# A change to a kernel

A Trainium2 kernel in raw Bass. Each change is traced through the code before it is run; then its result is given, and at the end why.

## The inputs

From the reference program:

~~~python
kernel_name = 'mk_seq_preln_d1_jaxref_r8_549cf1'
_drawn_inputs = setup_inputs
def setup_inputs(seed: int=0):
    np.random.seed(seed)
    _w = jnp.asarray
    def _L0_attn_setup():
        import jax, jax.numpy as jnp
        import numpy as np
        EPS = 1e-05
        HEADS = 16
        DIM_HEAD = 64
        SCALE = DIM_HEAD ** (-0.5)
        def _layernorm(x, g, b):
            mu = jnp.mean(x, axis=-1, keepdims=True)
            var = jnp.var(x, axis=-1, keepdims=True)
            return (x - mu) * jax.lax.rsqrt(var + EPS) * g + b
        key = jax.random.key(seed)
        ks = jax.random.split(key, 4)
        b, n, dim = (2, 256, 128)
        inner = HEADS * DIM_HEAD
        x = jax.random.normal(ks[0], (b, n, dim), dtype=jnp.float32)
        Wq = jax.random.normal(ks[1], (dim, inner), dtype=jnp.float32) * dim ** (-0.5)
        Wkv = jax.random.normal(ks[2], (dim, 2 * DIM_HEAD), dtype=jnp.float32) * dim ** (-0.5)
        Wo = jax.random.normal(ks[3], (inner, dim), dtype=jnp.float32) * inner ** (-0.5)
        return {'x': x, 'ln1_g': jnp.ones((dim,), jnp.float32), 'ln1_b': jnp.zeros((dim,), jnp.float32), 'Wq': Wq, 'Wkv': Wkv, 'Wo': Wo, 'ln2_g': jnp.ones((dim,), jnp.float32), 'ln2_b': jnp.zeros((dim,), jnp.float32)}
    _L0_attn_in = _L0_attn_setup()
    def _L0_ffn_setup():
        import jax, jax.numpy as jnp
        import numpy as np
        H = 128
        F = 512
        E = 8
        TOP_K = 2
        B, S = (1, 256)
        key = jax.random.key(seed)
        k0, k1, k2, k3 = jax.random.split(key, 4)
        hidden_states = jax.random.normal(k0, (B, S, H), dtype=jnp.float32)
        gate_w = jax.random.normal(k1, (E, H), dtype=jnp.float32) * 0.02
        gate_up_w = jax.random.normal(k2, (E, 2 * F, H), dtype=jnp.float32) * 0.02
        down_w = jax.random.normal(k3, (E, H, F), dtype=jnp.float32) * 0.02
        return {'hidden_states': hidden_states, 'gate_w': gate_w, 'gate_up_w': gate_up_w, 'down_w': down_w}
    _L0_ffn_in = _L0_ffn_setup()
    _d = {'L0_attn_x': _L0_attn_in['x'], 'L0_attn_ln1_g': _L0_attn_in['ln1_g'], 'L0_attn_ln1_b': _L0_attn_in['ln1_b'], 'L0_attn_Wq': _L0_attn_in['Wq'], 'L0_attn_Wkv': _L0_attn_in['Wkv'], 'L0_attn_Wo': _L0_attn_in['Wo'], 'L0_attn_ln2_g': _L0_attn_in['ln2_g'], 'L0_attn_ln2_b': _L0_attn_in['ln2_b'], 'L0_ffn_gate_w': _L0_ffn_in['gate_w'], 'L0_ffn_gate_up_w': _L0_ffn_in['gate_up_w'], 'L0_ffn_down_w': _L0_ffn_in['down_w']}
    _x0 = _d['L0_attn_x']
    _d['L0_attn_x'] = jax.random.normal(jax.random.fold_in(jax.random.key(seed), 1), (4, 512, 128), dtype=_x0.dtype)
    del _x0
    return _d
def setup_inputs(seed=0):
    import zlib
    import numpy as np
    out = dict(_drawn_inputs(seed))
    spreads = {'L0_attn_ln1_g': (1.0, 0.2),
     'L0_attn_ln1_b': (0.0, 0.1),
     'L0_attn_ln2_g': (1.0, 0.2),
     'L0_attn_ln2_b': (0.0, 0.1)}
    factors = {'L0_ffn_gate_w': 8.0, 'L0_ffn_gate_up_w': 8.0, 'L0_ffn_down_w': 8.0}
    for name, (base, spread) in spreads.items():
        noise = np.random.default_rng([zlib.crc32(name.encode()), seed]).standard_normal(out[name].shape)
        drawn = base * np.exp(spread * noise) if base else spread * noise
        out[name] = jnp.asarray(drawn.astype(out[name].dtype))
    for name, factor in factors.items():
        out[name] = (out[name] * factor).astype(out[name].dtype)
    return out
~~~

## The kernel

This version passes the check below. Parts that the changes do not touch are left out, as marked.

~~~python
from contextlib import ExitStack
import concourse.bass as bass
from concourse import mybir
F32 = mybir.dt.float32
F32R = mybir.dt.float32r
U32 = mybir.dt.uint32
ALU = mybir.AluOpType
ACT = mybir.ActivationFunctionType
AX_X = mybir.AxisListType.X
P = 128
HEADS = 16
DH = 64
EPS = 1e-5
UH = 8
UP = UH // 2
JT = 4
TOP_K = 2
Q_SLOTS = 10
SUM_SLOTS = 6
RAW_SLOTS = 5
SPREAD = 32
LOW_ROW = 32
def attention_schedule(units):
    slots, lead = UH * JT, MAX_LEAD
    placed = []
    def place(slot, order, kind, u, a):
        placed.append((slot, order, (kind, u, a)))
    for n, kind in enumerate(IN_STEPS):
        place(FIRST_V_AT if kind in ("V", "VC") else -1000 + n, 4, kind, 0, 0)
        for b in range(1, units // 2):
            place(2 * slots * (b - 1) + IN_AT[n] + (LATER if b == 1 else 0), 4, kind, b, 0)
    for b in range(units // 2 - 1):
        at, lag = (AFTER_AT, 2) if b < units // 2 - 2 else (LATE_AFTER_AT, 0.25)
        for n, kind in enumerate(AFTER_STEPS):
            place(2 * slots * (b + 1) + at[n], 4, kind, b, 0)
        for n in range(TOP_K * JT if b < units // 2 - 2 else EARLY_SENDS):
            place(2 * slots * (b + 1) + at[AFTER_STEPS.index("PLACE")] + lag * n, 4.5, "SEND", b, n)
    for pair in range(units * UP):
        u, p = divmod(pair, UP)
        at = (-30, -11, *FIRST_Q_AT)[pair] if pair < 4 else 8 * pair - 19 - lead
        place(at, 3, "Q", u, p)
        place(at + 1, 3, "QHI", u, p)
        place(-8 if pair == 1 else at + 1, 4, "QLO", u, p)
        for jt in range(JT):
            place(8 * pair + PV_AT[jt], 2, "PV", u, p * JT + jt)
        place(8 * pair + PV_AT[-1] + 1, 1, "RAW", u, p)
    for n in range(units * slots):
        u, a = divmod(n, slots)
        place(n, 0, "EXP", u, a)
        place(n - 15 if n < 12 else (n - 12) // 2 if n < 32 else n - 16 - lead, 1, "MAX", u, a)
    for n, (head, _) in enumerate(shifts(units)):
        place(FIRST_SHIFT_AT[n] if n < 2 else JT * head - lead + 1, 3, "SHIFT", n, 0)
    for u in range(units):
        after = slots * (u + 1)
        if u < units - 1:
            place(after + SUM_AT[0], 5, "SUM", u, 0)
            place(after + SUM_AT[1], 5, "SUM", u, 1)
            for n, kind in enumerate(RECIP_STEPS):
# ... lines 59 to 65 stand in the diff
            for n, (kind, a) in enumerate(LAST_STEPS):
                place(after + LAST_SUM_AT[1] + 1, 9 + n, kind, u, a)
    return [step for _, _, step in sorted(placed, key=lambda entry: entry[:2])]
MAX_LEAD = 6
IN_STEPS = ("STAT0", "APPLY0", "XT", "XL", "K", "KL", "V", "VC")
IN_AT = (5, 13, 17, 17, 21, 22, 25, 26)
# ... lines 72 to 79 stand in the diff
LAST_SUM_AT = (-7, 4)
LAST_STEPS = (("SUMS", 0), ("SPREAD", 0), ("RECIP", 0), ("GATHER", 0), ("NORM", 0), ("NORM", 1), ("OUT", 0),
              ("NORM", 2), ("OUT", 1), ("NORM", 3), ("OUT", 2), ("OUT", 3))
FIRST_Q_AT = (-3, 3)
FIRST_SHIFT_AT = (-7.5, 2)
FIRST_V_AT = 5
# ... lines 86 to 93 left out
ROW = P + 2
# ... lines 95 to 103 left out
def kernel_body(nc, x, ln1_g, ln1_b, wq, wkv, wo, ln2_g, ln2_b, gate_wT, gate_upT, downT,
                              eye, head_rows, sum_rows, low_parts, lower, out):
    NB, S, D = x.shape
    T = NB * S
    TPB = S // P
    E = gate_wT.shape[1]
    F = gate_upT.shape[2] // 2
    FC = F // P
    UNITS = NB * HEADS // UH
    PAIRS = HEADS // 2
    SCALE = float(DH) ** -0.5
    assert D == P and S == 4 * P and JT == TPB and UNITS == 2 * NB
    x_t = x.rearrange("b (p t) d -> b p t d", t=TPB)
    out_t = out.rearrange("b (p t) d -> b p t d", t=TPB)
    sorted_rows = nc.dram_tensor("sorted_rows", [(E + 1) * T, ROW], F32).ap()
# ... lines 119 to 122 left out
    for count, batches in ((LIST_TILES[0], NB - 2), (FIRST_TILES, NB - 1)):
        assert count * SLOT < TOP_K * batches * S - E * (SLOT - 1) + SLOT
    LB = NB - 1
    OLD_TILES = TOP_K * LB * S // SLOT + E - 1
    FILLS = (E + 1) * T // S
# ... lines 128 to 131 left out
    with ExitStack() as whole:
        def sb(stack, name, shape, dt=F32):
            return stack.enter_context(nc.sbuf_tensor(name, shape, dt))
        def ps(stack, name, shape):
            return stack.enter_context(nc.psum_tensor(name, shape, F32))
        def sem(name):
            return whole.enter_context(nc.semaphore(name))
# ... lines 139 to 147 left out
        yT = sb(whole, "yT", [P, S])
# ... lines 149 to 151 left out
        xr = sb(whole, "xr", [P, TOP_K, TPB, ROW])
        ids = sb(whole, "ids", [P, NB, TOP_K, TPB], U32)
        before = sb(whole, "before", [P, P])
# ... lines 155 to 184 left out
        tile_at = sb(whole, "tile_at", [P, 2, NT], U32)
        steps_more = sb(whole, "steps_more", [P, E, JS])
        steps_old = sb(whole, "steps_old", [P, E, JS])
        lengths = sb(whole, "lengths", [P, 2 * E])
        ends = sb(whole, "ends", [P, 2 * E])
# ... lines 190 to 196 stand in the diff
        headsel = sb(whole, "headsel", [P, UP, P], F32R)
        sums = sb(whole, "sums", [P, S])
        spread = sb(whole, "spread", [P, SPREAD])
        rinv = sb(whole, "rinv", [P, SPREAD])
        halves = sb(whole, "halves", [P, 2, SPREAD], F32R)
        rhl = sb(whole, "rhl", [P, S], F32R)
        raw = sb(whole, "raw", [P, RAW_SLOTS, S])
        ao = sb(whole, "ao", [P, 2, S])
        wof = sb(whole, "wof", [P, PAIRS, P])
        q_ps = ps(whole, "q_ps", [P, S])
        pv_ps = ps(whole, "pv_ps", [P, S])
        sum_ps = ps(whole, "sum_ps", [P, S])
        y_ps = ps(whole, "y_ps", [P, S])
        assert (NB - 1) % 2 == 1 and E == EXPERTS and S % SLOT == 0
# ... lines 211 to 241 left out
        w_in = [sem(f"w_in{e}") for e in range(E)]
# ... lines 243 to 253 left out
        def link_pool(pool, ins):
            ins.then_inc(pool_own, 1)
            count["pool"] += 1
            pool.wait_ge(pool_own, count["pool"])
# ... lines 258 to 270 left out
        def ln_rsqrt(pool, twice=False):
# ... lines 272 to 276 left out
            nc.gpsimd.tensor_scalar(neg_mean[:, :], moments[:, :, 0], -1.0, 1.0, ALU.mult, ALU.mult)
            link_pool(pool, nc.gpsimd.tensor_scalar(var_eps[:, :], moments[:, :, 1], scale, add, ALU.mult, ALU.add))
            link_pool(pool, nc.gpsimd.tensor_tensor(rstd[:, :], var_eps[:, :], minus_half[:, :], ALU.pow))
            nc.gpsimd.tensor_tensor(offset[:, :], neg_mean[:, :], rstd[:, :], ALU.mult).then_inc(ln_rstd, 1)
        def ln_apply(act, dst, src, tiles=range(TPB)):
            count["ln"] += 1
            act.wait_ge(ln_rstd, count["ln"])
            for t in tiles:
                last = nc.scalar.activation(dst[:, t, :], src[:, t, :], ACT.Identity, bias=offset[:, t:t + 1],
# ... lines 286 to 350 left out
        def after_gpsimd(pool, kind, b):
# ... lines 352 to 358 left out
            if kind == "YADD" and b < LB:
# ... lines 360 to 362 left out
                link_pool(pool, nc.gpsimd.tensor_tensor(z[:, :, :], z[:, :, :],
                                                        g2[:, :].unsqueeze(1).broadcast_to([P, TPB, P]), ALU.mult))
# ... lines 365 to 379 left out
        def last_norms(dve, kind, tiles, bank):
# ... lines 381 to 410 left out
            if kind == "XNORM":
# ... lines 412 to 415 left out
                for t in range(TPB):
                    last = nc.vector.tensor_scalar(xr[:, 0, t, 0:P], tiles[:, t, :], neg_mean[:, t:t + 1],
                                                   rstd[:, t:t + 1], ALU.add, ALU.mult)
                last.then_inc(x3_ready, 1)
        def after_vector(dve, kind, b, bank):
# ... lines 421 to 429 left out
            if kind == "CHOOSE0":
# ... lines 431 to 433 left out
                nc.vector.tensor_tensor(pr[:, :, :], logits, most[:, :].unsqueeze(2).broadcast_to([P, TPB, E]),
                                        ALU.subtract).then_inc(logit_less, 1)
            if kind == "CHOOSE1":
# ... lines 437 to 439 left out
                link(dve, nc.vector.tensor_tensor(pr[:, :, :], pr[:, :, :],
                                                  over[:, :].unsqueeze(2).broadcast_to([P, TPB, E]), ALU.mult))
            if kind == "CHOOSE2":
# ... lines 443 to 446 left out
                link(dve, nc.vector.tensor_tensor(eqs[:, :, :, :], eqs[:, :, :, :],
                                                  tri[:, :, :].unsqueeze(1).broadcast_to([P, TPB, E, E]), ALU.mult))
# ... lines 449 to 467 left out
            if kind == "CHOOSE5":
                link(dve, nc.vector.tensor_tensor(of_pick[:, :, :, :], pick[:, :, :, :],
                                                  pr[:, :, :].unsqueeze(1).broadcast_to([P, TOP_K, TPB, E]), ALU.mult))
# ... lines 471 to 473 left out
            if kind == "CHOOSE7":
                link(dve, nc.vector.reciprocal(over[:, :], most[:, :]))
                nc.vector.tensor_tensor(xr[:, :, :, P], share[:, :, :],
                                        over[:, :].unsqueeze(1).broadcast_to([P, TOP_K, TPB]), ALU.mult)
            if kind == "PLACE":
# ... lines 479 to 497 left out
                link(dve, nc.vector.tensor_tensor(of_pick[:, :, :, :], pick[:, :, :, :],
                                                  rank[:, :, :].unsqueeze(1).broadcast_to([P, TOP_K, TPB, E]),
                                                  ALU.mult))
# ... lines 501 to 506 left out
        def list_tiles(dve, kind, n):
# ... lines 508 to 510 left out
            if kind == "LIST0":
                link(dve, nc.vector.tensor_reduce(more[:, :], steps_more[:, :, :], AX_X, ALU.add))
                if n:
                    link(dve, nc.vector.tensor_tensor(more[:, :], more[:, :], begun[:, 0:E], ALU.subtract))
                other = more[:, :].unsqueeze(1).broadcast_to([P, E, E])
                link(dve, nc.vector.tensor_tensor(cmp[:, 0, :, :], other, tri[:, :, :], ALU.mult))
                link(dve, nc.vector.tensor_reduce(more_upto[:, :], cmp[:, 0, :, :], AX_X, ALU.add))
                link(dve, nc.vector.tensor_scalar(taken[:, :], more_upto[:, :], -1.0, float(count), ALU.mult, ALU.add))
# ... lines 519 to 521 left out
            if kind == "LIST1":
# ... lines 523 to 525 left out
                if n:
                    link(dve, nc.vector.tensor_tensor(turned_from[:, :], begun[:, 1:E + 1], begun[:, 0:E], ALU.subtract))
                    link(dve, nc.vector.tensor_tensor(more[:, :], more[:, :], turned_from[:, :], ALU.subtract))
            if kind == "LIST2":
                link(dve, nc.vector.tensor_tensor(passed[:, 0:count, 0:E], passed[:, 0:count, 0:E],
                                                  more[:, :].unsqueeze(1).broadcast_to(links), ALU.mult))
                link(dve, nc.vector.tensor_reduce(tile_j[:, 0:count], passed[:, 0:count, 0:E], AX_X, ALU.add))
                link(dve, nc.vector.tensor_tensor(tile_j[:, 0:count], places[:, 0:count], tile_j[:, 0:count], ALU.subtract))
# ... lines 534 to 537 left out
            if kind == "LIST3":
                set_list(dve, first, count)
                if n == len(LIST_TILES) - 1:
# ... lines 541 to 543 left out
                    link(dve, nc.vector.tensor_tensor(jumps[:, 0:E], starts[:, 1:E + 1], starts[:, 0:E], ALU.subtract))
                    link(dve, nc.vector.tensor_tensor(jumps[:, E:2 * E], starts[:, E + 1:2 * E + 1], starts[:, E:2 * E],
                                                      ALU.subtract))
                    link(dve, nc.vector.tensor_tensor(lengths[:, 0:E], starts[:, E:2 * E], starts[:, 0:E], ALU.subtract))
                    part_ends(dve, 0)
        def part_ends(dve, n):
            part = slice(n * E, (n + 1) * E)
            other = lengths[:, part].unsqueeze(1).broadcast_to([P, E, E])
            link(dve, nc.vector.tensor_tensor(cmp[:, n, :, :], other, tri[:, :, :], ALU.mult))
            link(dve, nc.vector.tensor_reduce(ends[:, part], cmp[:, n, :, :], AX_X, ALU.add))
            link(dve, nc.vector.tensor_tensor(ends[:, part], ends[:, part], lengths[:, part], ALU.add))
        def set_list(dve, first, count):
            link(dve, nc.vector.tensor_scalar(tile_j[:, 0:count], tile_j[:, 0:count], float(JS - 1), float(SLOT), ALU.min,
                                              ALU.mult))
            link(dve, nc.vector.scalar_tensor_tensor(out=tile_j[:, 0:count], in0=tile_e[:, 0:count], scalar=float(T),
                                                     in1=tile_j[:, 0:count], op0=ALU.mult, op1=ALU.add))
# ... lines 560 to 563 left out
        def list_rest(dve, kind):
            links = [P, REST, 2 * E]
            if kind == "LIST0":
                link(dve, nc.vector.tensor_reduce(more[:, :], steps_more[:, :, :], AX_X, ALU.add))
                link(dve, nc.vector.tensor_tensor(lengths[:, E:2 * E], more[:, :], starts[:, E:2 * E], ALU.subtract))
# ... lines 569 to 571 left out
            if kind == "LIST1":
# ... lines 573 to 575 left out
                link(dve, nc.vector.tensor_tensor(jumps[:, :], lengths[:, :], jumps[:, :], ALU.subtract))
                link(dve, nc.vector.tensor_scalar(second[:, :], tile_e[:, :], float(E) - 0.5, float(-E), ALU.is_gt, ALU.mult))
                link(dve, nc.vector.tensor_tensor(tile_e[:, :], tile_e[:, :], second[:, :], ALU.add))
            if kind == "LIST2":
                link(dve, nc.vector.tensor_tensor(passed[:, :, :], passed[:, :, :],
                                                  jumps[:, :].unsqueeze(1).broadcast_to(links), ALU.mult))
                link(dve, nc.vector.tensor_reduce(tile_j[:, :], passed[:, :, :], AX_X, ALU.add))
                link(dve, nc.vector.tensor_tensor(tile_j[:, :], places[:, :], tile_j[:, :], ALU.subtract))
                link(dve, nc.vector.tensor_tensor(tile_j[:, :], tile_j[:, :], starts[:, 0:1].broadcast_to([P, REST]),
                                                  ALU.add))
            if kind == "LIST3":
                set_list(dve, FIRST_TILES, REST)
        tile_expert = []
        def load_expert(pe, k):
            tile_expert.append(pe.value_load(tile_at[0:1, 0, k:k + 1], min_val=0, max_val=E - 1))
        def load_gate_up(sp, e):
            sp.dma_start(raw_w[:, e * 2 * F:(e + 1) * 2 * F], gate_upT[e]).then_inc(w_in[e], 16)
        def load_rows(sp, k, dst):
            at = sp.value_load(tile_at[0:1, 1, k:k + 1], min_val=0, max_val=(E + 1) * T - SLOT)
            sp.dma_start(dst, sorted_rows[bass.ds(at, SLOT), :]).then_inc(xs_in[tile_in(k)], 16)
        names = """wkv_in wq_in wo_in ones_set wkv_split wq_split headsel_set
# ... lines 597 to 608 stand in the diff
        vector_heads = [h for h in range(UNITS * UH) if vector_sums(h)]
        vec_sum = sem("vec_sum")
        def sums_done(eng, heads):
            eng.wait_ge(head_sum, sum(h < heads for h in gpsimd_heads))
            if any(h < heads for h in vector_heads):
                eng.wait_ge(vec_sum, sum(h < heads for h in vector_heads))
        def tail_vector(dve, kind, u, a):
            if kind == "RECIP":
                dve.wait_ge(spread_in, 32 * (u + 1))
                link(dve, nc.vector.reciprocal(rinv[:, :], spread[:, :]))
                if u >= 1:
                    dve.wait_ge(rhl_in, 32 * u)
                link(dve, nc.vector.tensor_copy(halves[:, 0, :], rinv[:, :]))
                nc.vector.tensor_tensor(halves[:, 1, :], rinv[:, :], halves[:, 0, :].bitcast(F32),
                                        ALU.subtract).then_inc(recip_done, 1)
            if kind == "NORM":
                k = u * UP + a
# ... lines 626 to 632 stand in the diff
            if kind == "SPREAD":
                sp.wait_ge(sums_copied, u + 1)
                if u >= 1:
                    sp.wait_ge(recip_done, u)
                for half in range(2):
                    sp.dma_start(spread[half * P // 2:(half + 1) * P // 2, :],
                                 sums[half:P:32, :]).then_inc(spread_in, 16)
            if kind == "GATHER":
                sp.wait_ge(recip_done, u + 1)
                if u >= 1:
                    sp.wait_ge(norm_mm, u * UP)
                else:
                    sp.wait_ge(consts_set, 1)
                for part in range(2):
                    sp.dma_start(rhl[part * LOW_ROW:part * LOW_ROW + UH, :].bitcast(F32),
                                 halves[:, part, :].bitcast(F32)).then_inc(rhl_in, 16)
        def tail_scalar(act, kind, u, a):
            if kind == "SUMS":
                act.wait_ge(sum_mm, 2 * (u + 1))
                if u >= 1:
                    act.wait_ge(spread_in, 32 * u)
                nc.scalar.activation(sums[:, :], sum_ps[:, :], ACT.Copy).then_inc(sums_copied, 1)
            if kind == "RAW":
                k = u * UP + a
                act.wait_ge(pv_mm, k + 1)
                if k >= RAW_SLOTS:
                    act.wait_ge(ao_ready, k - RAW_SLOTS + 1)
                nc.scalar.activation(raw[:, k % RAW_SLOTS, :], pv_ps[:, :], ACT.Copy).then_inc(raw_ready, 1)
            if kind == "OUT" and (u * UP + a) % PAIRS == PAIRS - 1:
                b = (u * UP + a) // PAIRS
                act.wait_ge(out_mm, PAIRS * (b + 1))
                if b >= 1:
                    act.wait_ge(y_turned, b)
# ... lines 666 to 672 stand in the diff
                sums_done(pe, 4 * (k + 1))
                if a == 0 and u >= 1:
                    pe.wait_ge(ao_ready, u * UP)
                for i in range(4):
                    last = nc.tensor.matmul(sum_ps[32 * i:32 * i + 32, :],
                                            sumsel[:, a, :],
                                            psums[:, (4 * k + i) % SUM_SLOTS, :],
                                            start=(a == 0), stop=(a == 1), skip_group_check=True)
                last.then_inc(sum_mm, 1)
            if kind == "NORM":
                k = u * UP + a
                pe.wait_ge(rhl_in, 32 * (u + 1))
                if k >= 1:
                    pe.wait_ge(ao_ready, k)
                nc.tensor.matmul(sum_ps[:, :], headsel[:, a, :], rhl[:, :], start=True,
                                 stop=True).then_inc(norm_mm, 1)
# ... lines 689 to 706 stand in the diff
            xl = sb(att, "xl", [P, 2, S], F32R)
            wqh = sb(att, "wqh", [P, HEADS * DH], F32R)
            wql = sb(att, "wql", [P, HEADS * DH], F32R)
            gcol = sb(att, "gcol", [P, 1])
            bcol = sb(att, "bcol", [P, 1])
            xn = x3
            xnT = z[:, :, :].rearrange("p t d -> p (t d)")
            khh = sb(att, "khh", [P, 2, S], F32R)
            kly = sb(att, "kly", [P, 2, S], F32R)
            v = sb(att, "v", [P, 2, TPB, DH])
            wkh = sb(att, "wkh", [P, P], F32R)
            wkl = sb(att, "wkl", [P, P], F32R)
            wvh = sb(att, "wvh", [P, DH], F32R)
            wvl = sb(att, "wvl", [P, DH], F32R)
            less_max = sb(att, "less_max", [P, 2, 32], F32R)
            mrow = sb(att, "mrow", [32, 2, P], F32R)
            prob = sb(att, "prob", [P, 4, JT, S])
            fold = sb(att, "fold", [P, 2, S])
            blank = raw_w[:, 0:TPB * ROW].rearrange("p (t c) -> p t c", c=ROW)
            idle_rows = q_hm[:, Q_SLOTS - 1, :]
            wq_raw = prob[:, 0, 0:2, :].rearrange("p a s -> p (a s)")
            wk_raw = prob[:, 1, 0, 0:P]
            wv_raw = prob[:, 1, 0, P:P + DH]
            hs_raw = raw[:, RAW_SLOTS - 1, :].rearrange("p (u n) -> p u n", n=P)
            max_ps = ps(att, "max_ps", [P, 2, S])
            s_ps = ps(att, "s_ps", [P, 2, S])
            blank_set = sem("blank_set")
# ... lines 734 to 738 left out
            block = att.enter_context(nc.Block())
            @block.sync
            def _(sp):
                sp.dma_start(x1[:, 0:TPB, :], x_t[0]).then_inc(x1_in[0], 16)
                for dst, src in ((ident[:, :], eye), (gcol[:, :], ln1_g.rearrange("(p o) -> p o", o=1)),
                                 (bcol[:, :], ln1_b.rearrange("(p o) -> p o", o=1)),
                                 (sumsel[:, :, :], sum_rows)):
                    sp.dma_start(dst, src).then_inc(consts_in, 16)
# ... lines 747 to 750 left out
                sp.dma_start(wof[:, :, :], wo.rearrange("(c p) n -> p c n", p=P)).then_inc(wo_in, 16)
                for half in range(2):
                    for part in range(2):
                        row = part * LOW_ROW + half * UH // 2
                        sp.dma_start(hs_raw[row:row + UH // 2, :, :],
                                     head_rows[half + 2 * part:P:32, :, :]).then_inc(hs_in, 16)
                for b in range(1, NB):
                    sp.dma_start(x1[:, b * TPB:(b + 1) * TPB, :], x_t[b]).then_inc(x1_in[b], 16)
                for dst, src in ((g2[:, :], ln2_g.partition_broadcast(P)), (b2[:, :], ln2_b.partition_broadcast(P)),
                                 (gw[:, :], gate_wT), (tri[:, :, :], lower)):
                    sp.dma_start(dst, src).then_inc(consts2_in, 16)
                for kind, u, a in steps:
                    tail_sync(sp, kind, u)
                    if kind == "SHIFT":
# ... lines 765 to 768 left out
                        for h in range(0, heads, 2):
                            slot = (head + h) % Q_SLOTS
                            first = (head % 4 + h) * JT
                            sp.dma_start(q_hm[DH:DH + 1, slot:slot + 2, :].bitcast(F32),
                                         mrow[first:first + 2 * JT, u % 2, :].bitcast(F32)).then_inc(mrow_in[u % 2], 16)
                        if u == 0:
                            sp.wait_ge(blank_set, 1)
                        for n in range(4 * u, min(4 * u + 4, FILLS)):
                            sp.dma_start(sorted_rows[n * S:(n + 1) * S, :].rearrange("(p r) c -> p r c", r=TPB),
# ... lines 778 to 784 stand in the diff
                for k in range(EARLY_ROWS):
                    load_rows(sp, k, xs_early[:, k, :])
            @block.gpsimd
            def _(pool):
                nc.gpsimd.memset(idle_rows.bitcast(F32), 0.0).then_inc(idle_set, 1)
                nc.gpsimd.memset(minus_half[:, :], -0.5).then_inc(half_set, 1)
                pool.wait_ge(half_set, 1)
                def split(raw_ap, high, low, done):
                    link_pool(pool, nc.gpsimd.tensor_scalar(high, raw_ap, 1.0, 1.0, ALU.mult, ALU.mult))
                    nc.gpsimd.tensor_tensor(low, raw_ap, high.bitcast(F32), ALU.subtract).then_inc(done, 1)
                def set_constants(pool):
                    link_pool(pool, nc.gpsimd.memset(blank[:, :, :], 0.0))
                    nc.gpsimd.memset(blank[:, :, P + 1].bitcast(U32), NOWHERE).then_inc(blank_set, 1)
                    link_pool(pool, nc.gpsimd.memset(ones[:, :], 1.0))
                    nc.gpsimd.affine_select(out=before[:, :], in_=ones[:, :], pattern=[[1, P]],
                                            compare_op=ALU.is_gt, fill=0.0, base=0, channel_multiplier=-1)
                    nc.gpsimd.iota(ids[:, :, :, :], pattern=[[S, NB], [T, TOP_K], [1, TPB]], base=0,
# ... lines 802 to 809 left out
                for kind, u, a in steps:
                    if kind == "STAT0":
                        ln_rsqrt(pool, twice=True)
                    if kind == "STAT0" and u == 0:
                        pool.wait_ge(wkv_in, 48)
                        split(wk_raw, wkh[:, :], wkl[:, :], wkv_split)
                        split(wv_raw, wvh[:, :], wvl[:, :], wkv_split)
                        pool.wait_ge(wq_in, 16)
                        for first, end in zip(WQ_PAIRS, WQ_PAIRS[1:]):
                            part = slice(first * P, end * P)
                            split(wq_raw[:, part], wqh[:, part], wql[:, part], wq_split)
                    if kind == "Q":
                        k = u * UP + a
                        pool.wait_ge(q_hi, 2 * (k + 1))
                        slots = slice(2 * k % Q_SLOTS, 2 * k % Q_SLOTS + 2)
                        nc.gpsimd.tensor_scalar(q_hm[0:DH, slots, :], q_hl[0:DH, slots, :].bitcast(F32),
                                                1.0, 1.0, ALU.mult, ALU.mult).then_inc(q_top, 1)
                        if k == 0:
                            link_pool(pool, nc.gpsimd.memset(headsel[:, :, :].bitcast(F32), 0.0))
                            link_pool(pool, nc.gpsimd.memset(rhl[:, :].bitcast(F32), 0.0))
                            pool.wait_ge(hs_in, 64)
                            for part in range(2):
                                held = slice(part * LOW_ROW, part * LOW_ROW + UH)
                                nc.gpsimd.tensor_scalar(headsel[held, :, :], hs_raw[held, :, :], 1.0, 1.0, ALU.mult,
                                                        ALU.mult).then_inc(headsel_set, 1)
                                pool.wait_ge(headsel_set, part + 1)
                            set_constants(pool)
                    if kind == "EXP" and a % JT == JT - 1:
                        head = u * UH + a // JT
                        if not vector_sums(head):
# ... lines 840 to 842 left out
                                pool.wait_ge(head_sum, done)
                            nc.gpsimd.tensor_tensor(fold[:, :, :], prob[:, head % 4, 0:2, :],
                                                    prob[:, head % 4, 2:4, :], ALU.add).then_inc(prob_folded, 1)
                            pool.wait_ge(prob_folded, done + 1)
                            if head >= SUM_SLOTS:
# ... lines 848 to 853 stand in the diff
                                                ALU.subtract).then_inc(xl_ready, 1)
                    if (kind, u) == ("YT", 0) or (kind == "VC" and u >= 1):
                        add_offset(pool, u)
                    if kind in AFTER_STEPS:
                        after_gpsimd(pool, kind, u)
# ... lines 859 to 861 left out
            def _(dve):
                nc.vector.memset(kly[DH:DH + 1, :, :].bitcast(F32), 1.0).then_inc(ones_set, 1)
                link(dve, nc.vector.memset(less_max[:, :, :].bitcast(F32), 0.0))
                for kind, u, a in steps:
# ... lines 866 to 869 left out
                    if (kind, u) == ("APPLY0", 0):
                        dve.wait_ge(ln_rstd, 1)
                        for t in range(TPB // 2, TPB):
                            last = nc.vector.tensor_scalar(xn[:, t, :], x1[:, t, :], neg_mean[:, t:t + 1],
                                                           rstd[:, t:t + 1], ALU.add, ALU.mult)
                        last.then_inc(xn_ready, 1)
                    if kind == "XT":
# ... lines 877 to 882 left out
                        nc.vector.tensor_scalar(xnT[:, :], q_ps[:, :], gcol[:, :], bcol[:, :], ALU.mult,
                                                ALU.add).then_inc(xnT_sb, 1)
                    if kind == "XL" and b == 0:
                        dve.wait_ge(xh_ready, 1)
                        nc.vector.tensor_tensor(xl[:, 0, :], xnT[:, :], xh[:, 0, :].bitcast(F32),
                                                ALU.subtract).then_inc(xl_ready, 1)
                    if kind == "KL":
                        dve.wait_ge(kh_ready, b + 1)
                        nc.vector.tensor_tensor(kly[0:DH, b % 2, :], k_bank(b)[0:DH, :],
                                                khh[0:DH, b % 2, :].bitcast(F32),
                                                ALU.subtract).then_inc(kl_ready, 1)
                    if kind == "QLO":
                        for hd in range(2):
                            h = 2 * (u * UP + a) + hd
                            dve.wait_ge(q_hi, h + 1)
                            nc.vector.tensor_tensor(q_hl[DH:P, h % Q_SLOTS, :], q_ps[DH * hd:DH * hd + DH, :],
                                                    q_hl[0:DH, h % Q_SLOTS, :].bitcast(F32),
                                                    ALU.subtract).then_inc(q_lo, 1)
# ... lines 901 to 912 left out
                    if kind == "SHIFT":
# ... lines 914 to 918 left out
                        for n in range(P // 32):
                            part = slice(32 * n, 32 * n + 32)
                            last = nc.vector.transpose(mrow[:, u % 2, part].bitcast(F32),
                                                       less_max[part, group % 2, :].bitcast(F32))
# ... lines 923 to 939 left out
            def _(act):
                for kind, u, a in steps:
# ... lines 942 to 947 left out
                    if kind == "XT":
                        act.wait_ge(xnT_sb, b + 1)
                        if b >= 2:
                            act.wait_ge(q_mm, (b - 1) * PAIRS)
# ... lines 952 to 959 left out
                    if kind == "QHI":
                        k = u * UP + a
# ... lines 962 to 987 left out
            def _(pe):
                def product(dst, wh, wl, mh, ml, start, stop):
                    nc.tensor.matmul(dst, wh, mh, start=start, stop=False, skip_group_check=True)
                    nc.tensor.matmul(dst, wl, mh, start=False, stop=False, skip_group_check=True)
                    return nc.tensor.matmul(dst, wh, ml, start=False, stop=stop, skip_group_check=True)
                def bank_read(kind, u, a):
                    if kind in AFTER_STEPS:
                        return after_bank_read(kind, u)
                    return {"XT": (xnT_sb, u + 1), "K": (kl_ready, u + 1), "V": (v_ready, u + 1),
                            "Q": (q_lo, 2 * (u * UP + a + 1))}[kind]
                def keep_busy(times):
                    for _ in range(times):
                        nc.tensor.matmul(y_ps[:, :], idle_rows[:, 0:P], idle_rows, start=True, stop=True)
# ... lines 1001 to 1004 left out
                for kind, u, a in steps:
# ... lines 1006 to 1029 left out
                    if kind == "Q":
                        c = (u * UP + a) % PAIRS
                        if u * UP + a in WQ_PAIRS[:-1]:
# ... lines 1033 to 1049 left out
                    if kind == "EXP":
# ... lines 1051 to 1059 left out
                        if a % (2 * JT) == 0:
                            pe.wait_ge(q_top, u * UP + i // 2 + 1)
# ... lines 1062 to 1064 left out
                        slot = k // JT % Q_SLOTS
                        nc.tensor.matmul(s_ps[:, k % 2, :], khh[:, b % 2, keys], q_hl[:, slot, :],
                                         start=True, stop=False)
                        nc.tensor.matmul(s_ps[:, k % 2, :], kly[0:DH + 1, b % 2, keys],
                                         q_hm[0:DH + 1, slot, :],
                                         start=False, stop=True).then_inc(score_mm, 1)
                    if kind == "PV":
                        pair, jt = divmod(a, JT)
                        k = u * UP + pair
# ... lines 1074 to 1081 left out
                                                    prob[:, head % 4, jt, :], start=(jt == 0),
                                                    stop=(jt == JT - 1))
                        if jt == JT - 1:
                            last.then_inc(pv_mm, 1)
                    if (kind, u, a) == ("SUM", last_unit, 1):
# ... lines 1087 to 1097 stand in the diff
            EOW = 16
            xs_first = sb(moe, "xs_first", [P, FIRST_TILES - EARLY_ROWS, ROW])
            xeh = sb(moe, "xeh", [P, 2, P], F32R)
            xel = sb(moe, "xel", [P, 2, P], F32R)
            xe = sb(moe, "xe", [P, 2, P])
            gl = sb(moe, "gl", [P, 2, F])
            ha = sb(moe, "ha", [P, 2, F])
            ht = sb(moe, "ht", [P, 2, F])
            spare = sb(moe, "spare", [P, 1])
            xs_rest = psums[:, :, :].rearrange("p k c -> p (k c)")[:, 0:REST * ROW].rearrange("p (k c) -> p k c", c=ROW)
            eow = raw[:, :, :].rearrange("p k c -> p (k c)")[:, 0:EOW * P].rearrange("p (k c) -> p k c", c=P)
            part_in = raw_w[:, 0:NB * TOP_K * S].rearrange("p (b n t d) -> p b n t d", b=NB, n=TOP_K, t=TPB)
            gate_ps = ps(moe, "gate_ps", [P, 2, F])
            up_ps = ps(moe, "up_ps", [P, 2, F])
# ... lines 1112 to 1114 left out
            def down_ps(k):
                return (y_ps if k >= TWO_BANKS and k % 2 else sum_ps)[:, 0:P]
            bank = y_ps
# ... lines 1118 to 1121 left out
            names = """wh_ready wd_in xt_mm xeh_ready xel_ready gate_mm up_mm gelu_done ha_ready ht_mm ht_ready
                eow_ready out_ready out_sent wl_ready wl_pool""".split()
# ... lines 1124 to 1133 left out
            assert SEND_AT >= BETWEEN["PLACE"] and EOW >= TOP_K * TPB + 4
# ... lines 1135 to 1148 left out
            def low_gate_up(eng, e, done):
                eng.wait_ge(wh_ready, e + 1)
                cols = slice(e * GU, (e + 1) * GU)
                eng.tensor_tensor(wl[:, cols], raw_w[:, cols], wh[:, cols].bitcast(F32), ALU.subtract).then_inc(done, 1)
            def low_gate_up_pieces(pool, e):
                pool.wait_ge(wh_ready, e + 1)
                for n in range(2):
                    cols = slice(e * GU + n * F, e * GU + (n + 1) * F)
                    nc.gpsimd.tensor_tensor(wl[:, cols], raw_w[:, cols], wh[:, cols].bitcast(F32),
                                            ALU.subtract).then_inc(wl_pool, 1)
# ... lines 1159 to 1161 left out
            def load_part(eng, b, n):
                eng.dma_start(part_in[:, b, n, :, :], parts[n * T + b * S:n * T + (b + 1) * S, :].rearrange(
                    "(p t) d -> p t d", t=TPB)).then_inc(parts_in[b], 16)
            half_in = sem("half_in")
            def load_last(eng, n):
                for half in range(2):
                    t = slice(half * TPB // 2, (half + 1) * TPB // 2)
                    eng.dma_start(part_in[:, LB, n, t, :], parts[n * T + LB * S:n * T + NB * S, :].rearrange(
# ... lines 1170 to 1174 left out
            block2 = moe.enter_context(nc.Block())
            @block2.sync
            def _(sp):
                def load_down(e):
                    sp.dma_start(wd[:, e * DN:(e + 1) * DN].rearrange("p (c n) -> p c n", n=P),
# ... lines 1180 to 1230 left out
            def _(dve):
                def x_low(k):
# ... lines 1233 to 1235 left out
                    nc.vector.tensor_tensor(xel[:, k % 2, :], xt_ps[:, :], xeh[:, k % 2, :].bitcast(F32),
                                            ALU.subtract).then_inc(xel_ready, 1)
                def hidden(k):
# ... lines 1239 to 1242 left out
                    nc.vector.tensor_tensor(ha[:, k % 2, :], up_ps[:, k % 2, :], gl[:, k % 2, :],
                                            ALU.mult).then_inc(ha_ready, 1)
                def weigh(k):
# ... lines 1246 to 1248 left out
                    nc.vector.tensor_scalar(eow[:, k % EOW, :], down_ps(k), rows(k)[:, P:P + 1], None,
                                            ALU.mult).then_inc(eow_ready, 1)
# ... lines 1251 to 1279 left out
            def _(act):
                def high_weights(e):
                    gate_up = slice(e * GU, (e + 1) * GU)
                    act.wait_ge(w_in[e], 16)
                    nc.scalar.activation(wh[:, gate_up], raw_w[:, gate_up], ACT.Copy).then_inc(wh_ready, 1)
# ... lines 1285 to 1334 left out
            def _(pe):
                def turn_in(k):
                    if k == 0:
                        pe.wait_ge(raw_ready, UNITS * UP)
# ... lines 1339 to 1353 left out
                def turn_hidden(k):
# ... lines 1355 to 1357 left out
                    for c in range(FC):
                        part = slice(c * P, (c + 1) * P)
                        last = nc.tensor.transpose(ht_ps[:, part], ha[:, k % 2, part], ident[:, :])
                    last.then_inc(ht_mm, 1)
                def down(k):
# ... lines 1363 to 1365 left out
                    else:
                        pe.wait_ge(ao_ready, UNITS * UP)
# ... lines 1368 to 1383 left out
                def up(k):
                    if k >= 2:
                        pe.wait_ge(ha_ready, k - 1)
                    times(up_ps[:, k % 2, :], k, F).then_inc(up_mm, 1)
# ... lines 1388 to 1394 left out
                for e in range(E):
                    pe.wait_ge(w_in[e], 16)
# ... lines 1397 to 1405 left out
                tail_tensor(pe, "OUT", last_unit, 0)
                tail_tensor(pe, "NORM", last_unit, 2)
                turn_hidden(0)
                tail_tensor(pe, "OUT", last_unit, 1)
                tail_tensor(pe, "NORM", last_unit, 3)
                up(2)
                tail_tensor(pe, "OUT", last_unit, 2)
                tail_tensor(pe, "OUT", last_unit, 3)
# ... lines 1414 to 1443 left out
        for part in range(2):
# ... lines 1445 to 1464 left out
    data = {
        "x": plain("L0_attn_x"), "ln1_g": plain("L0_attn_ln1_g"), "ln1_b": plain("L0_attn_ln1_b"),
        "wq": plain("L0_attn_Wq"), "wkv": plain("L0_attn_Wkv"), "wo": plain("L0_attn_Wo"),
        "ln2_g": plain("L0_attn_ln2_g"), "ln2_b": plain("L0_attn_ln2_b"),
        "gate_wT": turned("L0_ffn_gate_w", 1, 0), "gate_upT": turned("L0_ffn_gate_up_w", 0, 2, 1),
        "downT": turned("L0_ffn_down_w", 0, 2, 1), **constants(),
# ... lines 1471 to 1480 left out
~~~

## The check

Each version is built for the chip and then run in the instruction-level simulator with its race detector on. The run must end, and the outputs must be finite and agree with the reference within bounds. A version can fail by a data race, a semaphore race, a deadlock, NaN or inf, wrong values, a read of memory that it has not written, or a refusal by the build. The simulator fills memory that was never written with NaN and refuses most reads of bytes that still belong to an earlier tile.

## Change 1, to the kernel above

~~~diff
--- before.py
+++ after.py
@@ -59,7 +59,9 @@
                 place(after + RECIP_AT[n], 5, kind, u, 0)
             for c in range(UP):
                 place(after + NORM_AT[c], 5, "NORM", u, c)
-                place(after + NORM_AT[c] + OUT_LAG, 5, "OUT", u, c)
+                if u < SPLIT_UNITS:
+                    place(after + LOW_AT[c], 5, "LOW", u, c)
+                place(after + OUT_AT[c], 5, "OUT", u, c)
         else:
             for c, at in enumerate(LAST_SUM_AT):
                 place(after + at, 6, "SUM", u, c)
@@ -72,8 +74,12 @@
 AFTER_AT = (29, 30, 33, 45, 51, 52, 54, 54, 55, 57, 58, 60, 61, 63, 65, 67, 69, 84, 88, 92, 95)
 LATE_AFTER_AT = (29, 30, 33, 40, 45, 47, 48, 48, 49, 50, 52, 53, 54, 54.5, 55, 55, 56, 58, 59, 60, 61)
 PV_AT = (6, 8, 9, 11)
-NORM_AT = (14, 17, 19, 22)
-OUT_LAG = 5
+NORM_AT = (14, 16, 19, 21)
+LOW_AT = (18, 18, 22, 22)
+OUT_AT = (21, 23, 25, 27)
+HL_SLOTS = 3
+FIRST_WEIGHTS = 4
+SPLIT_UNITS = 6
 RECIP_STEPS = ("SUMS", "SPREAD", "RECIP", "GATHER")
 RECIP_AT = (6, 6, 9, 9)
 SUM_AT = (-7, 5)
@@ -190,7 +196,13 @@
         starts = sb(whole, "starts", [P, 2 * E + 1])
         jumps = sb(whole, "jumps", [P, 2 * E])
         second = sb(whole, "second", [P, REST])
-        raw_w = sb(whole, "raw_w", [P, E * 2 * F])
+        GU = 2 * F
+        with ExitStack() as split_units:
+            sb(split_units, "first_weights", [P, FIRST_WEIGHTS * GU])
+            woh = sb(split_units, "woh", [P, PAIRS, P], F32R)
+            hl = sb(split_units, "hl", [P, 2, HL_SLOTS, S], F32R)
+        raw_w = sb(whole, "raw_w", [P, E * GU])
+        assert PAIRS * P + 2 * HL_SLOTS * S == (E - FIRST_WEIGHTS) * GU
         xs_early = sb(whole, "xs_early", [P, EARLY_ROWS, ROW])
         psums = sb(whole, "psums", [P, SUM_SLOTS, S])
         sumsel = sb(whole, "sumsel", [P, 3, 32])
@@ -597,12 +609,12 @@
             x_turned xnT_sb xh_ready xl_ready k_mm kh_ready kl_ready v_mm v_ready
             q_mm q_hi q_lo q_top max_mm max_done mrow_ready score_mm exp_done
             pv_mm raw_ready prob_folded head_sum sum_mm recip_done norm_mm ao_ready
-            out_mm sums_copied spread_in rhl_in hs_in""".split()
+            out_mm sums_copied spread_in rhl_in hs_in ah_ready al_ready wo_split""".split()
         (wkv_in, wq_in, wo_in, ones_set, wkv_split, wq_split, headsel_set,
          x_turned, xnT_sb, xh_ready, xl_ready, k_mm, kh_ready, kl_ready, v_mm, v_ready,
          q_mm, q_hi, q_lo, q_top, max_mm, max_done, mrow_ready, score_mm, exp_done,
          pv_mm, raw_ready, prob_folded, head_sum, sum_mm, recip_done, norm_mm, ao_ready,
-         out_mm, sums_copied, spread_in, rhl_in, hs_in) = [sem(n) for n in names]
+         out_mm, sums_copied, spread_in, rhl_in, hs_in, ah_ready, al_ready, wo_split) = [sem(n) for n in names]
         def vector_sums(head):
             return head // UH == last_unit and head % UH in VECTOR_HEADS
         gpsimd_heads = [h for h in range(UNITS * UH) if not vector_sums(h)]
@@ -626,7 +638,15 @@
                 dve.wait_ge(norm_mm, k + 1)
                 dve.wait_ge(raw_ready, k + 1)
                 if k >= 2:
-                    dve.wait_ge(out_mm, k - 1)
+                    if k - 2 < SPLIT_UNITS * UP:
+                        dve.wait_ge(al_ready, k - 1)
+                    else:
+                        dve.wait_ge(out_mm, k - 1)
+                if u < SPLIT_UNITS:
+                    if k >= HL_SLOTS:
+                        dve.wait_ge(out_mm, k - HL_SLOTS + 1)
+                    nc.vector.tensor_tensor(hl[:, 0, k % HL_SLOTS, :], sum_ps[:, :], raw[:, k % RAW_SLOTS, :],
+                                            ALU.mult).then_inc(ah_ready, 1)
                 nc.vector.tensor_tensor(ao[:, k % 2, :], sum_ps[:, :], raw[:, k % RAW_SLOTS, :],
                                         ALU.mult).then_inc(ao_ready, 1)
         def tail_sync(sp, kind, u):
@@ -666,7 +686,7 @@
                 if b >= 1:
                     act.wait_ge(logit_mm, b)
                 nc.scalar.activation(yT[:, :], y_ps[:, :], ACT.Copy).then_inc(y_ready, 1)
-        def tail_tensor(pe, kind, u, a):
+        def tail_tensor(pe, kind, u, a, wol=None):
             b = u // 2
             if kind == "SUM":
                 k = 2 * u + a
@@ -689,18 +709,29 @@
             if kind == "OUT":
                 k = u * UP + a
                 c = k % PAIRS
-                pe.wait_ge(ao_ready, k + 1)
                 if k == 0:
                     pe.wait_ge(wo_in, 16)
                 if c == 0 and b >= 1:
                     pe.wait_ge(y_ready, b)
-                nc.tensor.matmul(y_ps[:, :], wof[:, c, :], ao[:, k % 2, :], start=c == 0,
-                                 stop=c == PAIRS - 1).then_inc(out_mm, 1)
+                slot = k % HL_SLOTS
+                if u >= SPLIT_UNITS:
+                    pe.wait_ge(ao_ready, k + 1)
+                    nc.tensor.matmul(y_ps[:, :], wof[:, c, :], ao[:, k % 2, :], start=c == 0,
+                                     stop=c == PAIRS - 1).then_inc(out_mm, 1)
+                else:
+                    pe.wait_ge(wo_split, min(k, PAIRS - 1) + 1)
+                    pe.wait_ge(ah_ready, k + 1)
+                    nc.tensor.matmul(y_ps[:, :], woh[:, c, :], hl[:, 0, slot, :], start=c == 0, stop=False)
+                    nc.tensor.matmul(y_ps[:, :], wol[:, c, :], hl[:, 0, slot, :], start=False, stop=False)
+                    pe.wait_ge(al_ready, k + 1)
+                    nc.tensor.matmul(y_ps[:, :], woh[:, c, :], hl[:, 1, slot, :], start=False,
+                                     stop=c == PAIRS - 1).then_inc(out_mm, 1)
         last_pv = max(n for n, step in enumerate(steps) if step[0] == "PV")
         tail_steps = [step for step in steps[last_pv:] if step[0] in ("RAW", *RECIP_STEPS, "NORM", "OUT")]
         assert all(step in tail_steps or step[0] in ("PV", "SUM") for step in steps[last_pv:])
         steps = [step for step in steps if step not in tail_steps]
         with ExitStack() as att:
+            wol = sb(att, "wol", [P, PAIRS, P], F32R)
             q_hl = sb(att, "q_hl", [P, Q_SLOTS, S], F32R)
             q_hm = sb(att, "q_hm", [P, Q_SLOTS, S], F32R)
             xh = sb(att, "xh", [P, 2, S], F32R)
@@ -778,7 +809,11 @@
                                          blank[:, :, :]).then_inc(rows_filled, 16)
                     if kind == "V" and u == NB - 1:
                         sp.wait_ge(rows_filled, 16 * FILLS)
-                        for e in range(E):
+                        for e in range(FIRST_WEIGHTS):
+                            load_gate_up(sp, e)
+                    if (kind, u, a) == ("OUT", SPLIT_UNITS - 1, UP - 1):
+                        sp.wait_ge(out_mm, SPLIT_UNITS * UP)
+                        for e in range(FIRST_WEIGHTS, E):
                             load_gate_up(sp, e)
                 sp.wait_ge(tiles_ready, 1)
                 sp.wait_ge(rows_sent, 16 * TOP_K * TPB * (LB - 1))
@@ -848,6 +883,23 @@
                                 pool.wait_ge(sum_mm, (head - SUM_SLOTS) // 4 + 1)
                             nc.gpsimd.tensor_tensor(psums[:, head % SUM_SLOTS, :], fold[:, 0, :], fold[:, 1, :],
                                                     ALU.add).then_inc(head_sum, 1)
+                        if 2 <= head < 2 + PAIRS:
+                            if head == 2:
+                                pool.wait_ge(wo_in, 16)
+                            part = head - 2
+                            link_pool(pool, nc.gpsimd.tensor_scalar(woh[:, part, :], wof[:, part, :], 1.0, 1.0, ALU.mult,
+                                                                    ALU.mult))
+                            nc.gpsimd.tensor_tensor(wol[:, part, :], wof[:, part, :], woh[:, part, :].bitcast(F32),
+                                                    ALU.subtract).then_inc(wo_split, 1)
+                    if kind == "LOW":
+                        k = u * UP + a
+                        slot = k % HL_SLOTS
+                        if k >= HL_SLOTS:
+                            pool.wait_ge(out_mm, k - HL_SLOTS + 1)
+                        pool.wait_ge(ao_ready, k + 1)
+                        pool.wait_ge(ah_ready, k + 1)
+                        nc.gpsimd.tensor_tensor(hl[:, 1, slot, :], ao[:, k % 2, :], hl[:, 0, slot, :].bitcast(F32),
+                                                ALU.subtract).then_inc(al_ready, 1)
                     if kind == "XL" and u >= 1:
                         pool.wait_ge(xh_ready, u + 1)
                         nc.gpsimd.tensor_tensor(xl[:, u % 2, :], xnT[:, :], xh[:, u % 2, :].bitcast(F32),
@@ -1087,11 +1139,11 @@
                         pe.wait_ge(tiles_ready, 1)
                         for k in range(OPEN):
                             load_expert(pe, k)
-                    tail_tensor(pe, kind, u, a)
+                    tail_tensor(pe, kind, u, a, wol)
                     if kind in AFTER_STEPS:
                         after_tensor(pe, kind, u, q_ps)
         with ExitStack() as moe:
-            GU, DN = 2 * F, FC * P
+            DN = FC * P
             wh = sb(moe, "wh", [P, E * GU], F32R)
             wl = sb(moe, "wl", [P, E * GU], F32R)
             wd = sb(moe, "wd", [P, E * DN])
~~~

### Trace

1. The hunks, in order.
- Schedule: adds "LOW" steps for u < 6; "OUT" moves to OUT_AT.
- Constants: NORM_AT (14,16,19,21), LOW_AT (18,18,22,22), OUT_AT (21,23,25,27), HL_SLOTS 3, FIRST_WEIGHTS 4, SPLIT_UNITS 6.
- Allocation: `first_weights`, `woh`, `hl` are allocated and freed, then `raw_w` takes the same bytes.
- Semaphores: `ah_ready`, `al_ready`, `wo_split` (two hunks).
- Vector NORM: new waits, new write of `hl[:, 0, slot]`.
- `tail_tensor` takes `wol`; OUT becomes three float32r matmuls for u < 6.
- `wol` is allocated in `att`.
- Sync: experts 0..3 load at V, experts 4..7 after `out_mm` 24.
- GpSimd: split of `wof` into `woh`, `wol`; the LOW step.
- PE call passes `wol`; `GU` moves up.

2. Sizes. NB = 4, S = 512, UNITS = 8, PAIRS = 8, UP = 4, F = 512, GU = 1024, E = 8. The assert reads 1024 + 3072 = 4 × 1024 and holds. `first_weights` covers columns 0..4095 of `raw_w`, `woh` 4096..5119, `hl` 5120..8191, if the freed range is reused from its start. Growth is `wol` alone, 4096 bytes per partition; the allocations in `whole` are partly left out, so no total can be formed.

3. Do live uses of `raw_w` meet `woh` or `hl`? `blank` is columns 0..519, inside `first_weights`. Experts 0..3 fill columns 0..4095, after `rows_filled`. Experts 4..7 overwrite `woh` and `hl` after `sp.wait_ge(out_mm, 24)`. Count 24 is the last matmul of k = 23, and the Trainium skill (PSUM — Partial Sum Buffer) states that matmuls start and complete in program order, so all PE reads are done. That matmul waited `al_ready` 24 and `ah_ready` 24, covering the Vector and GpSimd accesses to `hl`; `wo_split` 8 covers GpSimd's reads of `woh`. After the DMA, the bytes are read under `raw_w` behind `w_in[e]`, so the name matches the last writer.

4. Step order within unit u, offsets from `after` = 32(u+1), ties by placement order: NORM0 14, NORM1 16, LOW0 18, LOW1 18, NORM2 19, NORM3 21, OUT0 21, LOW2 22, LOW3 22, OUT1 23, OUT2 25, OUT3 27. At offset 21 both entries have key (21, 5). The loop places c = 0 (NORM0, LOW0, OUT0) before c = 3 (NORM3), and the sort is stable, so OUT0 precedes NORM3; the list above is corrected to OUT0, NORM3.

5. Deadlock over the three `hl` slots? For u = 0:
- Vector NORM0, NORM1 wait `norm_mm` 1, 2; PE NORM1 waits `ao_ready` 1.
- LOW0, LOW1 wait `ao_ready` and `ah_ready` 1, 2.
- Vector NORM2 waits `al_ready` 1, writes slot 2.
- PE order: NORM2, OUT0, NORM3. OUT0 waits `wo_split` 1, `ah_ready` 1, `al_ready` 1, all from earlier steps.
- Vector NORM3 waits `al_ready` 2 and `out_mm` 1, which OUT0 gives; slot 0 is rewritten.
- LOW2 waits `ao_ready` 3; LOW3 waits `out_mm` 1, `ao_ready` 4.

For u = 1, k = 4 waits `out_mm` 2, k = 5 waits 3, k = 6 waits 4, k = 7 waits 5 (OUT0 of the same unit). Each new wait points to a step placed earlier, which rules out a cycle among them.

6. The split of `wof`. Head h finishes its EXP at slot 4h+3; heads 2..9 give parts 0..7 at slots 11..39, whether or not `vector_sums(head)` holds, since the block sits outside that branch. The first OUT is at 32 + 21 = 53. `min(k, 7) + 1` gives 1..8, then stays 8. The read of `woh` by the subtract follows `link_pool`, and `wo_split` on the subtract therefore covers both writes. `wof` is read after `pool.wait_ge(wo_in, 16)`. `wol` is read only for u < 6, before the `att` block ends; the calls in the second block have u = 7 and take the `wof` branch with `wol=None` unused.

7. Reuse of `ao[:, k % 2]`. For k − 2 < 24 the only reader is LOW(k−2), which raises `al_ready` to k − 1; k = 25 waits 24, the final count. k = 26 waits `out_mm` 25, from OUT 24, the first reader of `ao` on PE. `out_mm` rises once per OUT in both branches. For u = 6: NORM k = 26 at offset 19 waits `out_mm` 25, given by OUT0 at offset 21. Does that close a cycle? PE order is NORM 26, OUT 24, NORM 27. OUT 24 waits `ao_ready` 25, already given by Vector NORM 24, and `y_ready` 3, since c = 0 and b = 3. `y_ready` 3 comes from ScalarE's step OUT k = 23, in unit 5, earlier. So OUT 24 runs, Vector 26 follows, PE NORM 27 gets `ao_ready` 27. Vector 27 waits `out_mm` 26; PE OUT 25 comes after PE NORM 27 and needs `ao_ready` 26, which is met. Between offsets 19 and 21 (slots 243..245) PE has steps that may wait on Vector work queued behind NORM 26. MAX n is placed at n − 22, so n ≤ 255 ends at slot 233; Q ends at 8·31 − 25 = 223; SHIFT ends at 4·62 − 5 = 243 at the latest. The batch-2 after-steps sit at 192 + LATE_AFTER_AT: 244, 245 for offsets 52, 53. Their PE waits are left out and are not guessed at. PV and EXP on PE depend on ScalarE and on shifts.

8. The last SHIFT, at 243 at the latest. `shifts` is left out; a SHIFT covers at least two heads, so the last starts at head 62 or earlier, slot ≤ 243 with order 3, ahead of NORM 26 (order 5) on Vector. It is not blocked. For Vector 27 at 245 waiting OUT 25 at 247, PE steps at 245..247 are EXP, PV and after-steps; the same unseen lines decide.

9. `sum_ps` and `raw` now have two Vector readers. PE NORM k+1 waits `ao_ready` k+1 and RAW waits `ao_ready`, both from the second instruction; `ah_ready` comes from the first. The same skill page gives VectorE's queue as strict FIFO. The detector still has to credit the first read through the second's increment; the printed code relies on that form in the SHIFT transposes (`last = nc.vector.transpose(...)`) and the APPLY0 loop, where one increment on the last instruction publishes the earlier writes. The two instructions write different tensors, with no read-after-write between them.

10. Reuse of `hl[:, 0, slot]` against LOW(k−3)'s read: `out_mm` k−2 comes from OUT(k−3)'s third matmul, behind `al_ready` k−2. `hl[:, 1, slot]` is guarded by GpSimd's own `out_mm` wait. Each new semaphore has one incrementing engine.

11. Operands and values. Vector takes one PSUM input and writes float32r to SBUF; GpSimd touches SBUF only. The matmuls are [128,128] by [128,512], one bank, `start` only at c = 0. The sum is woh·hi + wol·hi + woh·lo, the form of `product`; lo = ao − hi with both from the same product.

12. Weighing. No printed line yields a certain fault. Possible ones, in order met: SBUF overflow from `wol` at build, a race report on the first Vector read of `sum_ps`, a cycle in unit 6 through unseen after-steps. The riskiest new access is the DMA of experts 4..7 over `woh` and `hl`, closed by `sp.wait_ge(out_mm, SPLIT_UNITS * UP)`. The forecast is a pass.

Verdict before the run: it passes the check (chance of passing: 66 in 100).

### Result

The version passed the check. It also gave the right result on a Trainium2 chip.

## Why change 1 passed

A near version read memory that it had not written, or went out of bounds:

~~~text
RuntimeError: Attempt to read data for sbuf tensor raw_w (id: 95) accessed memory that's potentially conflicting with
  - raw_first (line 140, 
~~~

From that version to this one (the hunks that bear on the fault; 3 others are left out):

~~~diff
--- before.py
+++ after.py
@@ -197,4 +197,11 @@
         jumps = sb(whole, "jumps", [P, 2 * E])
         second = sb(whole, "second", [P, REST])
+        GU = 2 * F
+        with ExitStack() as split_units:
+            sb(split_units, "first_weights", [P, FIRST_WEIGHTS * GU])
+            woh = sb(split_units, "woh", [P, PAIRS, P], F32R)
+            hl = sb(split_units, "hl", [P, 2, HL_SLOTS, S], F32R)
+        raw_w = sb(whole, "raw_w", [P, E * GU])
+        assert PAIRS * P + 2 * HL_SLOTS * S == (E - FIRST_WEIGHTS) * GU
         xs_early = sb(whole, "xs_early", [P, EARLY_ROWS, ROW])
         psums = sb(whole, "psums", [P, SUM_SLOTS, S])
@@ -594,6 +601,6 @@
         def load_expert(pe, k):
             tile_expert.append(pe.value_load(tile_at[0:1, 0, k:k + 1], min_val=0, max_val=E - 1))
-        def load_gate_up(sp, e, dst):
-            sp.dma_start(dst, gate_upT[e]).then_inc(w_in[e], 16)
+        def load_gate_up(sp, e):
+            sp.dma_start(raw_w[:, e * 2 * F:(e + 1) * 2 * F], gate_upT[e]).then_inc(w_in[e], 16)
         def load_rows(sp, k, dst):
             at = sp.value_load(tile_at[0:1, 1, k:k + 1], min_val=0, max_val=(E + 1) * T - SLOT)
@@ -726,12 +732,5 @@
         steps = [step for step in steps if step not in tail_steps]
         with ExitStack() as att:
-            GU = 2 * F
-            raw_first = sb(att, "raw_first", [P, FIRST_WEIGHTS * GU])
-            with ExitStack() as split_units:
-                woh = sb(split_units, "woh", [P, PAIRS, P], F32R)
-                hl = sb(split_units, "hl", [P, 2, HL_SLOTS, S], F32R)
-            raw_late = sb(att, "raw_late", [P, (E - FIRST_WEIGHTS) * GU])
             wol = sb(att, "wol", [P, PAIRS, P], F32R)
-            assert PAIRS * P + 2 * HL_SLOTS * S == (E - FIRST_WEIGHTS) * GU
             q_hl = sb(att, "q_hl", [P, Q_SLOTS, S], F32R)
             q_hm = sb(att, "q_hm", [P, Q_SLOTS, S], F32R)
@@ -812,9 +811,9 @@
                         sp.wait_ge(rows_filled, 16 * FILLS)
                         for e in range(FIRST_WEIGHTS):
-                            load_gate_up(sp, e, raw_first[:, e * GU:(e + 1) * GU])
+                            load_gate_up(sp, e)
                     if (kind, u, a) == ("OUT", SPLIT_UNITS - 1, UP - 1):
                         sp.wait_ge(out_mm, SPLIT_UNITS * UP)
-                        for n in range(E - FIRST_WEIGHTS):
-                            load_gate_up(sp, FIRST_WEIGHTS + n, raw_late[:, n * GU:(n + 1) * GU])
+                        for e in range(FIRST_WEIGHTS, E):
+                            load_gate_up(sp, e)
                 sp.wait_ge(tiles_ready, 1)
                 sp.wait_ge(rows_sent, 16 * TOP_K * TPB * (LB - 1))
@@ -1141,10 +1140,9 @@
                         for k in range(OPEN):
                             load_expert(pe, k)
-                    tail_tensor(pe, kind, u, a, (woh, wol, hl))
+                    tail_tensor(pe, kind, u, a, wol)
                     if kind in AFTER_STEPS:
                         after_tensor(pe, kind, u, q_ps)
         with ExitStack() as moe:
-            GU, DN = 2 * F, FC * P
-            raw_w = sb(moe, "raw_w", [P, E * GU])
+            DN = FC * P
             wh = sb(moe, "wh", [P, E * GU], F32R)
             wl = sb(moe, "wl", [P, E * GU], F32R)
~~~

The weak place is the overlay: `woh` and `hl` share bytes with the expert weights, and those weights are written during attention and read in the `moe` block. It holds because `raw_w = sb(whole, "raw_w", [P, E * GU])` is one tensor for both phases. `load_gate_up` writes `raw_w[:, e * 2 * F:(e + 1) * 2 * F]`, and `high_weights` reads `raw_w[:, gate_up]` after `act.wait_ge(w_in[e], 16)`, so the last writer and the reader use one name. `first_weights` is only a spacer of 4096 columns that puts `woh` (1024) and `hl` (3072) under experts 4..7, whose loads follow `sp.wait_ge(out_mm, SPLIT_UNITS * UP)`, count 24.

The near version loaded the weights into `raw_first` and `raw_late`, allocated in `att`, and declared `raw_w = sb(moe, "raw_w", [P, E * GU])` afresh, counting on the same addresses. The printed weight loads never write under `raw_w`. The message names the pair: a read of `raw_w` conflicting with `raw_first`. The reading instruction is not named; it is likely the copy in `high_weights`. The rule is the simulator's, as the message shows: most reads under a new tensor of bytes last written under an earlier one are refused. The near version on a chip: not run.

The trace in hindsight. Step 3 decided it: the placement of `woh` and `hl`, the wait on `out_mm` 24, and the read under the name of the last writer, which is where the near version broke. Step 9 is false in "`sum_ps` and `raw` now have two Vector readers" if read for every unit: the second reader exists only for u < 6. Step 1 miscounts: the three new semaphores stand in one hunk, not two. Step 4 first lists NORM3 before OUT0, which is wrong, and corrects it within the step. Step 2 guessed that the freed range is reused from its start, and formed no space total. Steps 7 and 8 rested on left-out after-step waits and on `shifts`. The result settles the three doubts of step 12: the build found space for `wol`, no race was reported on `sum_ps`, and unit 6 did not hang.

To carry over. When a change lays tensors over shared SBUF bytes by freeing and reallocating, check for each read that the last write of those bytes was made under the same tensor name, and that the overwriting DMA waits for the last reader of the earlier tensors. A buffer filled in one phase and read in the next should be one tensor, written and read under the same tensor name.
